# A change to a kernel

A Trainium2 kernel in raw Bass. Each change is traced through the code before it is run; then its result is given, and at the end why.

## The inputs

From the reference program:

~~~python
kernel_name = 'mk_xattn_ffn_d4_seqx_r8_d6fe4b'
~~~

The reference program's inputs, by name, type and shape:

~~~text
x: float32 [16, 56, 128]
ctx_1024: float32 [16, 1500, 128]
mask_BxS2_bk0: bool [16, 1500]
L0_xattn_Wq: float32 [128, 128]
L0_ffn_Wg: float32 [128, 8]
L0_ffn_bg: float32 [8]
L0_ffn_W1: float32 [8, 128, 512]
L0_ffn_b1: float32 [8, 512]
L0_ffn_W2: float32 [8, 512, 128]
L0_ffn_b2: float32 [8, 128]
L1_xattn_Wq1: float32 [128, 128]
L1_xattn_Wk1: float32 [128, 128]
L1_xattn_Wv1: float32 [128, 128]
L1_xattn_Wq2: float32 [128, 128]
L1_xattn_Wk2: float32 [128, 128]
L1_xattn_Wv2: float32 [128, 128]
L1_xattn_fc1_w: float32 [128, 128]
L1_xattn_fc1_b: float32 [128]
L1_xattn_fc2_w: float32 [128, 128]
L1_xattn_fc2_b: float32 [128]
L1_xattn_ln1_g: float32 [128]
L1_xattn_ln1_b: float32 [128]
L1_xattn_ln2_g: float32 [128]
L1_xattn_ln2_b: float32 [128]
L1_xattn_ln3_g: float32 [128]
L1_xattn_ln3_b: float32 [128]
L1_ffn_w_gate: float32 [384, 128]
L1_ffn_w_up: float32 [384, 128]
L1_ffn_w_down: float32 [128, 384]
L2_xattn_Wq: float32 [128, 1024]
L2_xattn_bq: float32 [1024]
L2_xattn_Wv: float32 [128, 1024]
L2_xattn_bv: float32 [1024]
L2_xattn_Wfc: float32 [1152, 128]
L2_xattn_bfc: float32 [128]
L2_xattn_gamma: float32 [128]
L2_xattn_beta: float32 [128]
L2_ffn_Win: float32 [128, 64]
L2_ffn_bin_: float32 [64]
L2_ffn_W1: float32 [64, 16]
L2_ffn_b1: float32 [64, 16]
L2_ffn_W2: float32 [64, 16]
L2_ffn_b2: float32 [64]
L2_ffn_Wout: float32 [64, 128]
L2_ffn_bout: float32 [128]
L3_xattn_W_Q: float32 [128, 128]
L3_xattn_b_Q: float32 [128]
L3_xattn_W_K: float32 [128, 128]
L3_xattn_b_K: float32 [128]
L3_xattn_W_V: float32 [128, 128]
L3_xattn_b_V: float32 [128]
L3_xattn_W_O: float32 [128, 128]
L3_xattn_b_O: float32 [128]
L3_ffn_router_w: float32 [128, 8]
L3_ffn_w1: float32 [8, 128, 512]
L3_ffn_b1: float32 [8, 512]
L3_ffn_w2: float32 [8, 512, 128]
L3_ffn_b2: float32 [8, 128]
L3_ffn_gamma: float32 [8, 128]
L3_ffn_beta: float32 [8, 128]
~~~

## The kernel

This version passes the check below. Parts that the changes do not touch are left out, as marked.

~~~python
from contextlib import ExitStack
import numpy as np
import concourse.bass as bass
from concourse import mybir
F32 = mybir.dt.float32
F32R = mybir.dt.float32r
I32 = mybir.dt.int32
U8 = mybir.dt.uint8
ALU = mybir.AluOpType
ACT = mybir.ActivationFunctionType
X_AXIS = mybir.AxisListType.X
XY_AXES = mybir.AxisListType.XY
BATCH, TOK, D = 16, 56, 128
PAIRS = BATCH // 2
HALF = 64
KEYS = 1500
CHUNK = 125
CHUNKS = KEYS // CHUNK
BANKS = 3
BANK_KEYS = KEYS // BANKS
HEADS = 16
# ... lines 22 to 30 left out
M2, INNER = 64, 16
NEG = -3.0e38
HALF_TOK = BATCH // 2 * TOK
SETS = 4
# ... lines 35 to 41 stand in the diff
        self.eng, self.sem, self.n, self.base = eng, sem, 0, 0
    def __call__(self, ins):
        self.n += 1
        ins.then_inc(self.sem, 1)
# ... lines 46 to 48 left out
def wait_for(eng, sem, count):
    if not (isinstance(count, int) and count == 0):
        eng.wait_ge(sem, count)
# ... lines 52 to 66 left out
def live(known, lag, total):
    return known is None or lag <= known < total + lag
class Stack:
# ... lines 70 to 72 left out
    def sem(self, ctx, name):
        sem = ctx.enter_context(self.nc.semaphore(f"{self.stage}_{name}"))
# ... lines 75 to 90 left out
    def sb(self, ctx, name, shape, dt=F32):
        return ctx.enter_context(self.nc.sbuf_tensor(f"{self.stage}_{name}", shape, dt))
# ... lines 93 to 101 left out
        chain(v.scalar_tensor_tensor(out=out, in0=tt, scalar=1.5, in1=out, op0=ALU.add, op1=ALU.mult))
def layer_norm(v, chain, dst, src, w, eps, ready=None):
    stats, mv, rstd, work = w
    for t in range(PAIRS):
        last = v.bn_stats(stats[:, t, :], src[:, t, :])
# ... lines 107 to 111 left out
    for t in range(PAIRS):
        last = v.tensor_scalar(dst[:, t, :], src[:, t, :], mv[:, t, 0:1], rstd[:, t:t + 1],
# ... lines 114 to 120 left out
class Kernel(Stack):
# ... lines 122 to 172 left out
    def local_attention(self, stage, self_keys, load_ahead=None):
        nc, t = self.nc, self.t
        self.stage = stage
        X, XN, ident, blockm, PS = self.X, self.XN, self.ident, self.blockm, self.PS
        scale = 1.0 / np.sqrt(8.0) if self_keys else 1.0 / np.sqrt(float(D))
        with ExitStack() as ctx:
# ... lines 179 to 182 left out
            S = self.sb(ctx, "S", [128, PAIRS, 128])
# ... lines 184 to 219 left out
            def _(pe):
# ... lines 221 to 223 left out
                for k in range(2):
# ... lines 225 to 227 left out
                    mm.then_inc(xt_ps, 1)
# ... lines 229 to 252 left out
                for k in range(2):
# ... lines 254 to 257 left out
                    mm.then_inc(o_ps, 1)
# ... lines 259 to 265 left out
            def _(act):
                act.wait_ge(fold_ps, 1)
                act.copy(fold[:, :], PS[:, 7, 0:128]).then_inc(fold_in, 1)
                for k in range(2):
                    act.wait_ge(xt_ps, k + 1)
                    act.copy(flat(XT)[:, 512 * k:512 * k + 512], PS[:, k, :]).then_inc(xt_in, 1)
# ... lines 272 to 276 left out
                for k in range(2):
                    act.wait_ge(pt_ps, k + 1)
                    act.copy(flat(PT)[:, 512 * k:512 * k + 512], PS[:, k, :]).then_inc(pt_in, 1)
                for k in range(2):
                    act.wait_ge(o_ps, k + 1)
                    act.copy(flat(OT)[:, 512 * k:512 * k + 512], PS[:, 2 + k, :]).then_inc(o_in, 1)
            @block.vector
            def _(v):
# ... lines 285 to 312 left out
                v.tensor_tensor(S[:, :, :], S[:, :, :], red[:, 0, :].unsqueeze(2).to_broadcast([128, PAIRS, 128]),
                                ALU.subtract).then_inc(s_ready, 1)
# ... lines 315 to 332 left out
    def moe(self, stage, final):
        nc, t = self.nc, self.t
        self.stage = stage
        X, XN, ident, PS = self.X, self.XN, self.ident, self.PS
        W1, W2 = (t["L3_ffn_w1"], t["L3_ffn_w2"]) if final else (t["L0_ffn_W1"], t["L0_ffn_W2"])
        B1 = t["b1T3"] if final else t["b1T0"]
        with ExitStack() as ctx:
# ... lines 340 to 397 left out
            def _(pe):
                pe.wait_ge(w_in, 16 * SETUP_DMAS)
                for k in range(2):
# ... lines 401 to 403 left out
                    mm.then_inc(xt_ps, 1)
# ... lines 405 to 459 left out
            def _(act):
                for k in range(2):
                    act.wait_ge(xt_ps, k + 1)
                    act.copy(flat(XT)[:, 512 * k:512 * k + 512], PS[:, k, :]).then_inc(xt_in, 1)
                for k in range(2):
                    act.copy(flat(XTh)[:, 512 * k:512 * k + 512], PS[:, k, :]).then_inc(xth_in, 1)
# ... lines 466 to 580 left out
    def gates(self, v, chain, logits, lg, red, G, l_ready, p_ready, final, bias):
        shape = [128, PAIRS, EXPERTS]
        wide = lambda r: r.unsqueeze(2).to_broadcast(shape)
        L, cand, best, L2, P, less = (lg[:, k, :, :] for k in range(6))
# ... lines 585 to 590 left out
        for k, (src, hit) in enumerate(((L, best), (L2, cand))):
# ... lines 592 to 651 left out
    def cross_attention(self, w, col, row, gb, cT, c, w_in, cT_in, c_in, load_features, load_keys,
# ... lines 653 to 655 left out
        X, XN, ident, PS = self.X, self.XN, self.ident, self.PS
        scale = 1.0 / float(np.sqrt(8.0))
        with ExitStack() as ctx:
# ... lines 659 to 663 left out
            P = [self.sb(ctx, f"P{s}", [128, KEYS]) for s in range(2)]
# ... lines 665 to 676 left out
            inv_in, kidx_in = self.sem(ctx, "inv_in"), self.sem(ctx, "kidx_in")
# ... lines 678 to 878 left out
    def quantised_ffn(self, WQ):
        nc, t = self.nc, self.t
        self.stage = "l1q"
        X, XN, ident, PS = self.X, self.XN, self.ident, self.PS
# ... lines 883 to 994 left out
    def unit_ffn(self):
        nc, t = self.nc, self.t
        self.stage = "l2f"
        X, XN, ident, PS = self.X, self.XN, self.ident, self.PS
# ... lines 999 to 1010 left out
            S = self.sb(ctx, "S", [128, PAIRS * 128])
# ... lines 1012 to 1089 left out
    def head_attention(self, stage, J, weights, padded):
# ... lines 1091 to 1093 left out
        with ExitStack() as whole:
            QP = self.sb(whole, "QP", [128, BATCH * ROWS])
# ... lines 1096 to 1100 left out
            heads = lambda g: QP[:, :].rearrange("p (b h q) -> p b h q", b=BATCH, h=HEADS)[
# ... lines 1102 to 1104 left out
            def load_context(sp, b):
                one = bass.ds(b, 1)
                sp.dma_start(cT[:, :], t["ctxT"][one].rearrange("a d k -> d (a k)")).then_inc(raw_in, 16)
                sp.dma_start(c[:, :].rearrange("k (c d) -> k c d", d=D), t["ctx_1024"][one].rearrange(
                    "a (c k) d -> k (a c) d", k=CHUNK)).then_inc(raw_in, 16)
# ... lines 1110 to 1118 left out
    def fold_heads(self, stage, J, scale, QP, CH, cout, wx, XT, heads, tokens, weights,
# ... lines 1120 to 1122 left out
        X, XN, ident, PS = self.X, self.XN, self.ident, self.PS
        query_out = weights.get("query_out")
        with ExitStack() as ctx:
# ... lines 1126 to 1135 left out
            (w_in, b_ps, b_in, wide_in, c_in, xn_ready, xt_ps, xt_in, q_ps, q_in, step, ql_ps) = (
                self.sem(ctx, n) for n in ("w_in", "b_ps", "b_in", "wide_in", "c_in", "xn_ready", "xt_ps",
# ... lines 1138 to 1143 left out
            def _(sp):
# ... lines 1145 to 1150 left out
                for k, name in enumerate(("wk", "woT", "bq", "bv")):
                    src = weights[name] if k < 2 else weights[name].partition_broadcast(128)
                    sp.dma_start(wide[:, k, :], src).then_inc(wide_in, 16)
                load_context(sp, 0)
            @block.tensor
            def _(pe):
# ... lines 1157 to 1165 left out
                for k in range(2):
# ... lines 1167 to 1169 left out
                    mm.then_inc(xt_ps, 1)
# ... lines 1171 to 1182 left out
            def queries(eng, n):
                dst = heads(n % 2)[:, :, n // 2, :]
                src = PS[:, 4 + n % 4, 0:HALF_TOK].rearrange("p (b q) -> p b q", q=TOK)
                return dst, src
            @block.scalar
            def _(act):
                for g in range(8):
# ... lines 1190 to 1192 left out
                    act.copy(dst, PS[:, g, :]).then_inc(b_in, 1)
                for k in range(2):
                    act.wait_ge(xt_ps, k + 1)
                    if query_out is not None:
                        act.copy(flat(XT)[:, 512 * k:512 * k + 512], PS[:, 2 + k, :])
                    act.copy(flat(XTh)[:, 512 * k:512 * k + 512], PS[:, 2 + k, :]).then_inc(xt_in, 1)
                act.wait_ge(c_in, 1)
                for n in range(0, 2 * HEADS, 2):
                    act.wait_ge(q_ps, n + 1)
                    dst, src = queries(act, n)
# ... lines 1203 to 1205 left out
            def _(v):
# ... lines 1207 to 1217 left out
                for g in range(4):
                    v.wait_ge(b_in, g + 1)
                    v.tensor_tensor(BHl[:, 512 * g:512 * g + 512], PS[:, g, :],
                                    BHh[:, 512 * g:512 * g + 512], ALU.subtract).then_inc(bl_in, 1)
                for k in range(2):
                    v.wait_ge(xt_in, k + 1)
                    v.tensor_tensor(flat(XTl)[:, 512 * k:512 * k + 512], PS[:, 2 + k, :],
                                    flat(XTh)[:, 512 * k:512 * k + 512], ALU.subtract).then_inc(xtl_in, 1)
                for n in range(1, 2 * HEADS, 2):
                    v.wait_ge(q_ps, n + 1)
                    dst, src = queries(v, n)
                    v.tensor_scalar(dst, src, scale, cq[:, n // 2:n // 2 + 1], ALU.mult, ALU.add
                                    ).then_inc(ql_ps, 1)
    def attend(self, stage, QP, QH, QL, padded, cT, c, raw_in, load_context):
        nc, t = self.nc, self.t
        self.stage = stage + "att"
        ident, PS = self.ident, self.PS
        with ExitStack() as ctx:
            cTh, cTl = (self.sb(ctx, n, [128, 2, KEYS], F32R) for n in ("cTh", "cTl"))
            cc = self.sb(ctx, "cc", [CHUNK, 2, CHUNKS, 2, D], F32R)
            P = [self.sb(ctx, f"P{s}", [128, KEYS]) for s in range(2)]
# ... lines 1239 to 1245 left out
            (high_in, split, split_step, q_in, e_ps, top_in, p_in, pn_in, pt_ps, hi_in, lo_in,
             o_ps, pair_in, single_in, inv_in, mask_in) = (self.sem(ctx, n) for n in (
# ... lines 1248 to 1254 left out
            LAG, BT = 4, BATCH_TILES
            UNROLL = 2 * BT
# ... lines 1257 to 1267 left out
            def bank(j):
# ... lines 1269 to 1285 left out
            def _(g):
                chain = Chain(g, split_step)
                def low_part(slot, k):
                    half = slice(k % 2 * (KEYS // 2), (k % 2 + 1) * (KEYS // 2))
                    some = slice(k % 2 * (CHUNKS // 2), (k % 2 + 1) * (CHUNKS // 2))
# ... lines 1291 to 1297 left out
                def split_query(n, m):
# ... lines 1299 to 1303 left out
                    g.tensor_tensor(QL[m % 2][:, :], QP[:, at], QH[m % 2][:, :], ALU.subtract).then_inc(q_in, 1)
# ... lines 1305 to 1321 left out
            def _(pe):
                def one(n, u, known):
# ... lines 1324 to 1346 left out
                    if live(known, back, TILES):
# ... lines 1348 to 1379 left out
                        if chunks[-1] == CHUNKS - 1:
                            mm.then_inc(o_ps, size)
                run_steps(pe, TILES, LAG, UNROLL, one)
            @block.scalar
            def _(act):
                def high_part(slot, k):
                    if k == 0:
                        act.copy(cTh[:, slot, :], cT[:, :]).then_inc(high_in, 1)
                    else:
                        act.copy(cc[:, slot, :, 0, :], c[:, :].rearrange("k (c d) -> k c d", d=D)
                                 ).then_inc(high_in, 1)
                def mask_part(slot):
                    act.activation(maskb[:, :], mask8[slot][:, :], ACT.Copy, scale=NEG).then_inc(mask_in, 1)
                def one(n, u, known):
                    s, s1 = u % 2, (u + 1) % 2
                    if live(known, 1, TILES):
                        u1 = (u - 1) % UNROLL
                        if known is None or known - 1 - place_free(u1) >= 0:
                            act.wait_ge(o_ps, n - place_free(u1))
# ... lines 1399 to 1403 left out
                    if live(known, 0, TILES):
                        act.wait_ge(top_in, n + 1)
                        if known is None or known >= 2:
                            act.wait_ge(pt_ps, 3 * n - 3)
                            act.wait_ge(inv_in, n - 1)
                        Pv = P[s][:, :].rearrange("p (b k) -> p b k", b=BANKS)
                        act.activation(Pv, Pv if padded else PS[:, 3 * s:3 * s + 3, 0:BANK_KEYS], ACT.Exp,
                                       bias=neg[:, s:s + 1], accum_out=total[:, s:s + 1]).then_inc(p_in, 1)
                    back, size, chunks = piece(u)
                    if size == 2 and chunks[0] > 0 and live(known, back, TILES):
                        a = (u - back) % UNROLL
                        act.wait_ge(o_ps, n - back + 2)
# ... lines 1416 to 1418 left out
                        else:
                            for j in range(2):
                                act.copy(QP[:, bass.ds((n - back + j) * 128, 128)],
                                         PS[:, bank(a), 128 - 128 * j:256 - 128 * j]).then_inc(pair_in, 1)
                    if padded and u % BT == BT - 1 and (known is None or known < TILES - BT):
                        act.wait_ge(mask_raw[1 - u // BT], n // UNROLL * 16 + 16 + 16 * (u // BT))
                        settle(act, self.passed)
                        mask_part(1 - u // BT)
                    if u % BT in (1, 3) and (known is None or known < TILES - BT):
                        b = n // BT
                        act.wait_ge(raw_in, 32 * b + 64)
                        if known is None or known >= BT:
                            act.wait_ge(e_ps if u % BT == 1 else o_ps, BT * b)
# ... lines 1432 to 1440 left out
            def _(v):
                def one(n, u, known):
                    s, s1 = u % 2, (u + 1) % 2
                    if live(known, 0, TILES):
                        v.wait_ge(e_ps, n + 1)
                        E = PS[:, 3 * s:3 * s + 3, 0:BANK_KEYS]
                        if padded:
# ... lines 1448 to 1456 left out
                            v.tensor_scalar(neg[:, s:s + 1], top[:, s:s + 1], -1.0, None,
                                            ALU.mult).then_inc(top_in, 1)
                        else:
                            v.tensor_reduce(neg[:, s:s + 1], E, XY_AXES, ALU.max, negate=True
                                            ).then_inc(top_in, 1)
# ... lines 1462 to 1469 left out
                    if live(known, 0, TILES):
                        v.wait_ge(p_in, n + 1)
                        v.reciprocal(inv[:, s:s + 1], total[:, s:s + 1]).then_inc(inv_in, 1)
                        v.wait_ge(inv_in, n + 1)
# ... lines 1474 to 1476 left out
                    if size == 1 and live(known, back, TILES):
                        v.wait_ge(o_ps, n - back + 1)
                        low = PS[:, bank((u - back) % UNROLL), 128:256]
                        v.tensor_copy(O[:, :], low).then_inc(o_low, 1)
                        v.wait_ge(o_low, (n - back + 1) // BT)
                        v.tensor_tensor(QP[:, bass.ds((n - back) * 128, 128)],
                                        PS[:, bank((u - back) % UNROLL), 0:128], O[:, :], ALU.add
                                        ).then_inc(single_in, 1)
                v.wait_ge(high_in, 1)
                v.tensor_tensor(cTl[:, 0, :], cT[:, :], cTh[:, 0, :], ALU.subtract).then_inc(split, 2)
                v.wait_ge(high_in, 2)
                v.tensor_tensor(cc[:, 0, :, 1, :], c[:, :].rearrange("k (c d) -> k c d", d=D),
                                cc[:, 0, :, 0, :], ALU.subtract).then_inc(split, 2)
                run_steps(v, TILES, LAG, UNROLL, one)
    def combine(self, stage, QP, CH, cout, wx, XT, heads, tokens, weights):
        nc, t = self.nc, self.t
        self.stage = stage + "comb"
        X, XN, ident, PS = self.X, self.XN, self.ident, self.PS
        query_out, norm = weights.get("query_out"), weights.get("norm")
        with ExitStack() as ctx:
# ... lines 1497 to 1509 left out
            def _(pe):
                for g in range(2):
# ... lines 1512 to 1514 left out
                    for h in range(HEADS):
                        mm = pe.matmul(z, CH[:, h, :], heads(g)[:, :, h, :],
# ... lines 1517 to 1534 left out
            def _(v):
# ... lines 1536 to 1539 left out
                if norm:
                    chain(v.tensor_copy(Z[:, :, :], zp))
                    layer_norm(v, chain, XN, Z, ln, 1e-5)
                    v.wait_ge(gb_in, 32)
                    self.affine(v, chain, XN, gb)
                    chain(v.tensor_tensor(X[:, :, :], X[:, :, :], XN[:, :, :], ALU.add))
                else:
                    chain(v.tensor_tensor(X[:, :, :], zp, X[:, :, :], ALU.add))
    def small_head_attention(self):
        t = self.t
        self.stage = "l3"
# ... lines 1551 to 1557 stand in the diff
    def attend_sets(self, OC, cout, WOS, wos_in):
        nc, t = self.nc, self.t
        self.stage = "l3att"
        X, XN, ident, PS = self.X, self.XN, self.ident, self.PS
        scale = 1.0 / float(np.sqrt(8.0))
        GROUPS = BATCH * SETS
        LAG, UNROLL = 5, 2 * SETS
        HROWS = SET_ROWS // 2
        ROWS17 = SETS * VCOLS
        with ExitStack() as ctx:
            QM = self.sb(ctx, "QM", [96 + BATCH, SETS * BATCH * TOK], F32R)
            Q3 = QM[0:96, :].rearrange("p (g b q) -> p g b q", g=SETS, b=BATCH)
            maskb = QM[96:96 + BATCH, 0:KEYS]
            QB = [self.sb(ctx, f"QB{s}", [99, SETS, SET_ROWS], F32R) for s in range(2)]
# ... lines 1572 to 1578 stand in the diff
            OB = self.sb(ctx, "OB", [SETS * VCOLS, SETS, SET_ROWS])
            BM = self.sb(ctx, "BM", [96, SETS])
            negm = self.sb(ctx, "negm", [HROWS, 2, 2])
            negs = self.sb(ctx, "negs", [HROWS, 2, 2, 3], F32R)
# ... lines 1583 to 1591 left out
            some = self.sb(early, "some", [BATCH, 2])
            somew = self.sb(early, "somew", [BATCH, 128])
            fcol = self.sb(early, "fcol", [128, BATCH])
# ... lines 1595 to 1610 stand in the diff
            ct_in = [self.sem(ctx, f"ct_in{s}") for s in range(2)]
            oc_in = self.sem(ctx, "oc_in")
            block = ctx.enter_context(nc.Block())
# ... lines 1614 to 1618 left out
            def _(sp):
# ... lines 1620 to 1633 left out
                one_row = lambda p, m: self.ones[0:p, 0:CHUNK].unsqueeze(1).to_broadcast([p, m, CHUNK])
                for s in range(2):
                    sp.dma_start(KS[s][97:99, :, :].bitcast(F32).rearrange("p g (c k) -> p (g c) k", k=CHUNK),
                                 one_row(2, SETS * CHUNKS)).then_inc(ones_in, 16)
# ... lines 1638 to 1640 left out
                def remap(b):
# ... lines 1642 to 1649 left out
                    for g in range(SETS):
                        for r, src, done in ((0, kh, kh_in), (1, kh, kh_in), (2, kl, kl_in)):
                            sp.wait_ge(done, BANKS * b + BANKS)
                            sp.dma_start(KS[s][32 * r:32 * r + 32, g, :].bitcast(F32),
                                         src[32 * g:32 * g + 32, :].bitcast(F32)).then_inc(ks_in[s][g], 16)
                def extract(b):
                    sp.wait_ge(o_in, SETS * (b + 1))
                    for h in range(SETS):
                        rows = slice(VCOLS * h, VCOLS * h + VCOLS)
                        sp.dma_start(OC[rows, b, :, :], OB[rows, :, TOK * h:TOK * h + TOK]
                                     ).then_inc(oc_in, 16)
# ... lines 1661 to 1667 stand in the diff
                                sp.dma_start(WOS[at:at + 8, :, :], t["L3_xattn_W_O"].rearrange(
                                    "(g h j) d -> h j g d", g=SETS, h=SETS)[h]).then_inc(wos_in, 16)
                    else:
                        extract(b - 1)
                    if b + 2 < BATCH:
                        sp.wait_ge(v_ps, BANKS * (b + 1))
# ... lines 1674 to 1679 left out
            def project_keys(pe, s, i, bank):
                pe.matmul(PS[:, bank, 0:BANK_KEYS], wk[:, :], cT[s][:, BANK_KEYS * i:BANK_KEYS * i + BANK_KEYS],
                          start=True, stop=True).then_inc(k_ps, 1)
            def project_values(pe, s, i, bank):
                for j in range(4):
                    at = CHUNK * (4 * i + j)
                    mm = pe.matmul(PS[0:CHUNK, bank, 128 * j:128 * j + 128], cT[s][:, at:at + CHUNK], wv[:, :],
                                   start=True, stop=True)
                mm.then_inc(v_ps, 1)
            @block.tensor
            def _(pe):
                pe.wait_ge(w_in, 48)
                pe.wait_ge(ct_in[0], 16)
                for i in range(BANKS):
                    project_keys(pe, 0, i, i)
                for i in range(BANKS):
                    project_values(pe, 0, i, 3 + i)
                for k in range(2):
                    pe.wait_ge(xn_ready, k + 1)
                    for j in range(4):
                        mm = pe.transpose(PS[:, 6 + k, 128 * j:128 * j + 128], XN[:, 4 * k + j, :], ident[:, :])
                    mm.then_inc(xt_ps, 1)
                pe.wait_ge(q_w_in, 16 * (3 + 3 * SETS + 3))
                pe.wait_ge(kl_in, 1)
# ... lines 1704 to 1712 left out
                def one(n, u, known):
                    b = n // SETS
                    def rows(half):
                        s, g = u // SETS, u % SETS
                        if half == 0:
                            pe.wait_ge(ks_in[s][g], n // UNROLL * 48 + 48)
                        if half == 0 and g == 0:
                            pe.wait_ge(mask_in[s], n // UNROLL * 16 + 16)
                            if known == 0:
                                pe.wait_ge(ones_in, 64)
                        if half == 0:
                            pe.wait_ge(qb_in, n + 1)
                        if known is None or known + half > 0:
                            pe.wait_ge(top_in, 2 * n + half)
                        for i in range(BANKS):
                            if i == 2 and half == 0:
                                if g > 0 and live(known, 1, GROUPS - SETS):
                                    pe.wait_ge(kl_in, b * BANKS + BANKS + g)
                                if g == 0 and live(known, 8, GROUPS):
                                    pe.wait_ge(inv_in, (n - SETS) // SETS)
# ... lines 1733 to 1736 left out
                        mm.then_inc(sr_ps, 1)
                    def turned(part):
                        s, g = (u - 1) % UNROLL // SETS, (u - 1) % SETS
                        if part == 0:
                            pe.wait_ge(m_in, n)
                            thirds = (n - 1) // SETS * BANKS + (BANKS, None, BANKS + 1, BANKS + 2)[g] if g != 1 else 0
                        if known is None or known - 1 + part > 0:
                            pe.wait_ge(p_in, 2 * n - 2 + part)
# ... lines 1745 to 1751 stand in the diff
                        mm.then_inc(st_ps, 1)
                    def maxima():
                        if known is None or known >= 3:
                            pe.wait_ge(o_in, n - 2)
                        pe.wait_ge(negs_in, n)
# ... lines 1757 to 1759 left out
                        mm.then_inc(t_ps, 1)
                    def values(chunks):
                        s, g = (u - 2) % UNROLL // SETS, (u - 2) % SETS
                        if chunks[0] == 0:
                            pe.wait_ge(m_in, n - 1)
                            if known is None or known >= 4:
                                pe.wait_ge(o_in, n - 3)
                            pe.wait_ge(vl_in, (n - 2) // SETS * BANKS + BANKS)
                        parts = 1 if chunks[0] < PART else 2
                        pe.wait_ge(pl_in, 2 * n - 4 + parts)
                        if parts == 1:
                            pe.wait_ge(p_in, 2 * n - 2)
# ... lines 1772 to 1781 stand in the diff
                                               start=first, stop=last)
                        if last:
                            mm.then_inc(o_ps, 1)
                    if live(known, 2, GROUPS):
                        values((0, 1, 2, 3))
                    if live(known, 1, GROUPS):
                        maxima()
                    if live(known, 0, GROUPS):
                        rows(0)
                    if live(known, 1, GROUPS):
                        turned(0)
                    if live(known, 2, GROUPS):
                        values((4, 5, 11))
                    if live(known, 0, GROUPS):
                        rows(1)
                    if live(known, 1, GROUPS):
                        turned(1)
                    if live(known, 2, GROUPS):
                        values((6, 7, 8, 9, 10))
                    g, more = u % SETS, known is None or known < GROUPS - SETS
                    if g < BANKS and more:
                        if g == 0:
                            pe.wait_ge(ct_in[1 - u // SETS], (b + 1) // 2 * 16 + 16)
                        pe.wait_ge(top_in, 2 * n + 2)
                        project_keys(pe, 1 - u // SETS, g, 2)
                    if g == 3 and live(known, 7, GROUPS):
                        if known is None or known < GROUPS:
                            pe.wait_ge(top_in, 2 * n + 2)
                        pe.wait_ge(oc_in, n // SETS * (16 * SETS))
                        pe.matmul(PS[0:ROWS17, 2, 0:SET_ROWS], SEL[:, :, :].rearrange("p h c -> p (h c)"),
                                  OC[:, bass.ds((n - SETS) // SETS, 1), :, :].rearrange("p b g q -> p (b g q)"),
                                  start=True, stop=True).then_inc(den_ps, 1)
                    if g >= 2 and more:
                        pe.wait_ge(p_in, 2 * n)
                        project_values(pe, 1 - u // SETS, g - 2, 5)
                    if g == 0 and (known is None or SETS <= known < GROUPS):
                        pe.wait_ge(p_in, 2 * n)
                        project_values(pe, u // SETS, 2, 5)
                run_steps(pe, GROUPS, LAG, UNROLL, one, peeled=1)
            def high_keys(act, b, i, bank):
                act.wait_ge(k_ps, b * BANKS + i + 1)
                act.activation(kh[:, BANK_KEYS * i:BANK_KEYS * i + BANK_KEYS], PS[:, bank, 0:BANK_KEYS],
                               ACT.Identity, bias=bk[:, 0:1]).then_inc(kh_in, 1)
            heads = lambda s, i: VS[s][:, 4 * i:4 * i + 4, :, :].rearrange(
                "p k g (h c) -> p (k g h) c", c=VCOLS)
            def values_out(act, b, s, i, bank):
# ... lines 1828 to 1835 stand in the diff
                act.copy(maskf[:, :], mask8[:, :]).then_inc(maskf_in, 1)
                act.wait_ge(w_in, 48)
                for i in range(BANKS):
                    high_keys(act, 0, i, i)
                act.wait_ge(cleared, 1)
                values_out(act, 0, 0, 0, 3)
                for k in range(2):
                    act.wait_ge(xt_ps, k + 1)
                    act.copy(flat(XT)[:, 512 * k:512 * k + 512], PS[:, 6 + k, :]).then_inc(xt_in, 1)
                for i in range(1, BANKS):
                    values_out(act, 0, 0, i, 3 + i)
                for n in range(2 * SETS):
                    act.wait_ge(t2_in, n + 1)
                    act.copy(queries(n), wide(t2[n % 2][:, :])).then_inc(qh_in, 1)
                def one(n, u, known):
                    b = n // SETS
                    s = (u - 1) % 2
                    def powers(part):
                        act.wait_ge(st_ps, 2 * n - 1 + part)
                        if part == 0 and (known is None or known >= 3):
                            act.wait_ge(o_ps, n - 2)
# ... lines 1857 to 1865 stand in the diff
                        if a % SETS == 0 and (known is None or known - 2 >= SETS):
                            act.wait_ge(oc_in, (n - 2) // SETS * (16 * SETS))
                        act.copy(OB[:, a % SETS, :], PS[0:SETS * VCOLS, 6 + u % 2, 0:SET_ROWS]
# ... lines 1869 to 1876 stand in the diff
                    if g < BANKS and more:
                        if g == 0:
                            for x in range(SETS):
                                act.wait_ge(ks_in[u // SETS][x], n // UNROLL * 48 + 48)
# ... lines 1881 to 1883 left out
                    if g == 0 and (known is None or SETS <= known < GROUPS):
                        values_out(act, b, u // SETS, 2, 5)
                run_steps(act, GROUPS, LAG, UNROLL, one, peeled=1)
            @block.gpsimd
            def _(g):
                chain = Chain(g, self.sem(ctx, "built"))
                ones = lambda s: VS[s][:, :, :, :].rearrange("p k g (h c) -> p (k g h) c", c=VCOLS)[
                    :, :, VCOLS - 1:VCOLS].bitcast(F32)
# ... lines 1892 to 1898 stand in the diff
                    rows = BM[32 * r:32 * r + 32, :]
                    chain(g.affine_select(out=rows, in_=rows, compare_op=ALU.is_ge, fill=0.0, base=0,
                                          pattern=[[-8, SETS]], channel_multiplier=1))
                    chain(g.affine_select(out=rows, in_=rows, compare_op=ALU.is_ge, fill=0.0, base=7,
                                          pattern=[[8, SETS]], channel_multiplier=-1))
# ... lines 1904 to 1913 stand in the diff
                                    ).then_inc(q3_in, 1)
                def block_queries(b, s, x):
                    g.tensor_tensor(
# ... lines 1917 to 1938 stand in the diff
                        block_queries(b + 1, 1 - u // SETS, x)
                    if live(known, 1, GROUPS):
# ... lines 1941 to 1948 stand in the diff
                chain = Chain(v, step)
                def low_keys(b, i, bank):
                    at = slice(BANK_KEYS * i, BANK_KEYS * i + BANK_KEYS)
# ... lines 1952 to 1957 stand in the diff
                chain(v.tensor_scalar(some[:, 1:2], some[:, 0:1], -1.0, 1.0, ALU.mult, ALU.add))
                v.tensor_copy(somew[:, :], some[:, 1:2].to_broadcast([BATCH, 128])).then_inc(some_in, 1)
                v.tensor_scalar(maskb[:, :], maskf[:, :], some[:, 1:2], HIDDEN, ALU.mult, ALU.mult
                                ).then_inc(maskb_in, 1)
                for i in range(BANKS):
# ... lines 1963 to 1967 left out
                def scaled(n):
# ... lines 1969 to 1971 left out
                    v.scalar_tensor_tensor(
                        out=wide(t2[n % 2][:, :]), in0=wide(PS[0:96, 6 + n % 2, 0:HALF_TOK]),
                        scalar=bq3[:, n // 2:n // 2 + 1],
                        in1=fcol[0:96, 8 * (n % 2):8 * (n % 2) + 8].unsqueeze(2).to_broadcast([96, 8, TOK]),
# ... lines 1976 to 1981 stand in the diff
                    if g > 0 and live(known, 1, GROUPS - SETS):
# ... lines 1983 to 1988 stand in the diff
                        a = (u - 1) % UNROLL
# ... lines 1990 to 1995 stand in the diff
                                        ALU.max, negate=True).then_inc(top_in, 1)
                    if g == 0 and live(known, 8, GROUPS):
                        v.wait_ge(inv_in, (n - SETS) // SETS)
                        settle(v, self.passed)
                        on = OC[:, bass.ds((n - UNROLL) // SETS, 1), :, :].rearrange("p b g q -> p (b g) q")
                        v.tensor_tensor(on, on, inv[:, :, :], ALU.mult).then_inc(on_in, 1)
                    if live(known, 0, GROUPS):
                        v.wait_ge(sr_ps, 2 * n + 2)
                        v.tensor_reduce(negm[:, u % 2, 1:2], PS[0:HROWS, 0:3, 0:BANK_KEYS], XY_AXES,
                                        ALU.max, negate=True).then_inc(top_in, 1)
                        v.wait_ge(top_in, 2 * n + 2)
                        if known is None or known >= 2:
                            v.wait_ge(t_ps, n - 1)
                        v.tensor_copy(negs[:, u % 2, :, 1], negm[:, u % 2, :]).then_inc(nh_in, 1)
# ... lines 2010 to 2021 stand in the diff
        nc = self.nc
        self.stage = "l3comb"
        X, ident, PS = self.X, self.ident, self.PS
        with ExitStack() as ctx:
# ... lines 2026 to 2033 left out
            def _(pe):
                for h in range(2):
                    for g in range(SETS):
                        mm = pe.matmul(PS[:, 4 + h, 0:HALF_TOK], WOS[:, g, :], OC[:, 8 * h:8 * h + 8, g, :],
# ... lines 2038 to 2074 left out
def xattn_ffn_layers(nc, t, out):
    k = Kernel(nc, t, out)
    with ExitStack() as ctx:
        k.stage = "all"
        k.passed = k.sem(ctx, "passed")
        k.X, k.XN = k.sb(ctx, "X", [128, PAIRS, D]), k.sb(ctx, "XN", [128, PAIRS, D])
# ... lines 2081 to 2084 left out
        k.PS = ctx.enter_context(nc.psum_tensor("PS", [128, 8, 512], F32))
# ... lines 2086 to 2132 left out
~~~

## The check

Each version is built for the chip and then run in the instruction-level simulator with its race detector on. The run must end, and the outputs must be finite and agree with the reference within bounds. A version can fail by a data race, a semaphore race, a deadlock, NaN or inf, wrong values, a read of memory that it has not written, or a refusal by the build. The simulator fills memory that was never written with NaN and refuses most reads of bytes that still belong to an earlier tile.

## Change 1, to the kernel above

~~~diff
--- before.py
+++ after.py
@@ -35,7 +35,7 @@
 SET_ROWS = HEADS // SETS * TOK
 VCOLS = 17
 PART = CHUNKS // 2
-SPLIT = PART - 1
+HALVED = CHUNKS - 1
 HIDDEN = -2.0 ** 126
 class Chain:
     def __init__(self, eng, sem):
@@ -1551,7 +1551,7 @@
         with ExitStack() as whole:
             OC = self.sb(whole, "OC", [SETS * VCOLS, BATCH, SETS, TOK])
             cout = self.sb(whole, "cout", [128, 1])
-            WOS = self.sb(whole, "WOS", [SETS * VCOLS, SETS, D])
+            WOS = self.XN[0:SETS * VCOLS, 0:SETS, :]
             wos_in = self.sem(whole, "wos_in")
             self.attend_sets(OC, cout, WOS, wos_in)
             self.join_sets(OC, cout, WOS)
@@ -1572,7 +1572,6 @@
             KS = [self.sb(ctx, f"KS{s}", [99, SETS, KEYS], F32R) for s in range(2)]
             VS = [self.sb(ctx, f"VS{s}", [CHUNK, CHUNKS, SETS, SETS * VCOLS], F32R) for s in range(2)]
             cT = [self.sb(ctx, f"cT{s}", [128, KEYS]) for s in range(2)]
-            VF = self.sb(ctx, "VF", [CHUNK, 64, 8])
             SEL = self.sb(ctx, "SEL", [ROWS17, SETS, VCOLS])
             inv = self.sb(ctx, "inv", [ROWS17, SETS, TOK])
             kh, kl = (self.sb(ctx, n, [128, KEYS], F32R) for n in ("kh", "kl"))
@@ -1595,16 +1594,16 @@
             ln = self.norm_scratch(early)
             early.close()
             P = [self.sb(ctx, f"P{s}", [CHUNK, CHUNKS, SET_ROWS]) for s in range(2)]
-            PH, PL = ([self.sb(ctx, f"{n}{s}", [CHUNK, 2, SPLIT, SET_ROWS], F32R) for s in range(2)]
+            PH, PL = ([self.sb(ctx, f"{n}{s}", [CHUNK, HALVED, SET_ROWS], F32R) for s in range(2)]
                       for n in ("PH", "PL"))
             (w_in, q_w_in, mask_raw, ones_in, cleared, xn_ready, step, maskf_in, some_in, f_ps, fcol_in,
              xt_ps, xt_in, q_ps, t2_in, qh_in, q3_in, maskb_in) = (self.sem(ctx, n) for n in (
                  "w_in", "q_w_in", "mask_raw", "ones_in", "cleared", "xn_ready", "step", "maskf_in",
                  "some_in", "f_ps", "fcol_in", "xt_ps", "xt_in", "q_ps", "t2_in", "qh_in", "q3_in",
                  "maskb_in"))
-            (k_ps, kh_in, kl_in, v_ps, vh_in, vf_in, vl_in, den_ps, inv_in, on_in, qb_in, sr_ps, top_in, nh_in, negs_in, t_ps, m_in,
+            (k_ps, kh_in, kl_in, v_ps, vh_in, vl_in, wos_clear, den_ps, inv_in, on_in, qb_in, sr_ps, top_in, nh_in, negs_in, t_ps, m_in,
              st_ps, p_in, ph_in, pl_in, o_ps, o_in) = (self.sem(ctx, n) for n in (
-                 "k_ps", "kh_in", "kl_in", "v_ps", "vh_in", "vf_in", "vl_in", "den_ps", "inv_in", "on_in", "qb_in", "sr_ps", "top_in", "nh_in",
+                 "k_ps", "kh_in", "kl_in", "v_ps", "vh_in", "vl_in", "wos_clear", "den_ps", "inv_in", "on_in", "qb_in", "sr_ps", "top_in", "nh_in",
                  "negs_in", "t_ps", "m_in", "st_ps", "p_in", "ph_in", "pl_in", "o_ps", "o_in"))
             mask_in = [self.sem(ctx, f"mask_in{s}") for s in range(2)]
             ks_in = [[self.sem(ctx, f"ks_in{s}{g}") for g in range(SETS)] for s in range(2)]
@@ -1661,7 +1660,7 @@
                 remap(0)
                 for b in range(BATCH):
                     if b == 0:
-                        sp.wait_ge(cleared, 1)
+                        sp.wait_ge(wos_clear, 1)
                         for h in range(SETS):
                             for r in range(2):
                                 at = VCOLS * h + 8 * r
@@ -1745,7 +1744,7 @@
                         for k in range(PART):
                             if k == 4 and part == 0 and g != 1 and (
                                     known is None or known - 1 < GROUPS - (SETS if g else 0)):
-                                pe.wait_ge(vf_in, thirds)
+                                pe.wait_ge(vl_in, thirds)
                             at = CHUNK * (PART * part + k)
                             mm = pe.matmul(PS[0:CHUNK, 3 + k // 2, SET_ROWS * (k % 2):SET_ROWS * (k % 2) + SET_ROWS],
                                            KS[s][:, g, at:at + CHUNK], QB[s][:, g, :], start=True, stop=True)
@@ -1772,10 +1771,10 @@
                         out = PS[0:SETS * VCOLS, 6 + u % 2, 0:SET_ROWS]
                         for k in chunks:
                             first, last = k == 0, k == CHUNKS - 2
-                            if k % PART < SPLIT:
-                                pe.matmul(out, VS[s][:, k, g, :], PH[u % 2][:, k // PART, k % PART, :],
+                            if k < HALVED:
+                                pe.matmul(out, VS[s][:, k, g, :], PH[u % 2][:, k, :],
                                           start=first, stop=False)
-                                mm = pe.matmul(out, VS[s][:, k, g, :], PL[u % 2][:, k // PART, k % PART, :],
+                                mm = pe.matmul(out, VS[s][:, k, g, :], PL[u % 2][:, k, :],
                                                start=False, stop=last)
                             else:
                                 mm = pe.matmul(out, VS[s][:, k, g, :].bitcast(F32), P[u % 2][:, k, :],
@@ -1828,8 +1827,6 @@
                 src = PS[0:CHUNK, bank, :].rearrange("p (x j) -> p x j", j=8)
                 act.wait_ge(v_ps, b * BANKS + i + 1)
                 act.copy(heads(s, i)[:, :, 0:8], src).then_inc(vh_in, 1)
-                act.wait_ge(vl_in, b * BANKS + i)
-                act.copy(VF[:, :, :], src).then_inc(vf_in, 1)
             @block.scalar
             def _(act):
                 act.wait_ge(mask_raw, 16)
@@ -1857,9 +1854,10 @@
                         act.activation(
                             P[s][:, PART * part:PART * part + PART, :].rearrange("p (i j) r -> p i (j r)", j=2),
                             PS[0:CHUNK, 3:6, 0:2 * SET_ROWS], ACT.Exp).then_inc(p_in, 1)
-                    def high_part():
-                        act.wait_ge(p_in, 2 * n - 1)
-                        act.copy(PH[s][:, 0, :, :], P[s][:, 0:SPLIT, :]).then_inc(ph_in, 1)
+                    def high_part(part):
+                        some = slice(PART * part, min(PART * part + PART, HALVED))
+                        act.wait_ge(p_in, 2 * n - 1 + part)
+                        act.copy(PH[s][:, some, :], P[s][:, some, :]).then_inc(ph_in, 1)
                     def outputs():
                         a = (u - 2) % UNROLL
                         act.wait_ge(o_ps, n - 1)
@@ -1869,8 +1867,9 @@
                                  ).then_inc(o_in, 1)
                     if live(known, 1, GROUPS):
                         powers(0)
-                        high_part()
+                        high_part(0)
                         powers(1)
+                        high_part(1)
                     if live(known, 2, GROUPS):
                         outputs()
                     g, more = u % SETS, known is None or known < GROUPS - SETS
@@ -1892,7 +1891,6 @@
                 chain(g.memset(ones(0), 1.0))
                 chain(g.memset(ones(1), 1.0))
                 chain(g.memset(negs[:, :, :, :].bitcast(F32), 1.0))
-                chain(g.memset(WOS[:, :, :], 0.0))
                 chain(g.memset(SEL[:, :, :], 0.0))
                 chain(g.memset(BM[:, :], 1.0))
                 for r in range(3):
@@ -1904,10 +1902,6 @@
                 chain(g.affine_select(out=SEL[:, :, :], in_=SEL[:, :, :], compare_op=ALU.not_equal, fill=1.0,
                                       base=1 - VCOLS, pattern=[[-VCOLS, SETS], [0, VCOLS]], channel_multiplier=1))
                 g.sem_inc(cleared, 1)
-                def low_values(b, s, i):
-                    g.wait_ge(vf_in, b * BANKS + i + 1)
-                    g.tensor_tensor(heads(s, i)[:, :, 8:16], VF[:, :, :], heads(s, i)[:, :, 0:8], ALU.subtract
-                                    ).then_inc(vl_in, 1)
                 def low_queries(n):
                     g.wait_ge(qh_in, n + 1)
                     g.tensor_tensor(queries(n)[32:64], wide(t2[n % 2][32:64, :]), queries(n)[32:64], ALU.subtract
@@ -1917,22 +1911,15 @@
                         QB[s][0:96, x, :].rearrange("p (h q) -> p h q", q=TOK),
                         Q3[0:96, x, bass.ds(b, 1), :].to_broadcast([96, SETS, TOK]),
                         BM[:, :].unsqueeze(2).to_broadcast([96, SETS, TOK]), ALU.mult).then_inc(qb_in, 1)
-                for i in range(BANKS):
-                    low_values(0, 0, i)
-                g.wait_ge(vl_in, BANKS)
                 for n in range(2 * SETS):
                     low_queries(n)
                 g.wait_ge(q3_in, 2 * SETS)
                 for x in range(SETS):
                     block_queries(0, 0, x)
+                g.wait_ge(xt_ps, 2)
+                g.memset(WOS, 0.0).then_inc(wos_clear, 1)
                 def one(n, u, known):
                     b, x = n // SETS, u % SETS
-                    if x == 3 and live(known, 1, GROUPS - SETS):
-                        low_values(b + 1, 1 - u // SETS, 0)
-                    if x == 0 and live(known, 1, GROUPS - SETS):
-                        low_values(b, u // SETS, 1)
-                    if x == 1 and (known is None or SETS < known < GROUPS):
-                        low_values(b, u // SETS, 2)
                     if known is None or known < GROUPS - SETS:
                         g.wait_ge(sr_ps, 2 * n)
                         settle(g, self.passed)
@@ -1941,8 +1928,9 @@
                         s = (u - 1) % 2
                         for part in range(2):
                             g.wait_ge(ph_in, 2 * n - 1 + part)
-                            g.tensor_tensor(PL[s][:, part, :, :], P[s][:, PART * part:PART * part + SPLIT, :],
-                                            PH[s][:, part, :, :], ALU.subtract).then_inc(pl_in, 1)
+                            some = slice(PART * part, min(PART * part + PART, HALVED))
+                            g.tensor_tensor(PL[s][:, some, :], P[s][:, some, :], PH[s][:, some, :],
+                                            ALU.subtract).then_inc(pl_in, 1)
                 run_steps(g, GROUPS, LAG, UNROLL, one, peeled=1)
             @block.vector
             def _(v):
@@ -1952,6 +1940,10 @@
                     v.wait_ge(kh_in, b * BANKS + i + 1)
                     v.scalar_tensor_tensor(out=kl[:, at], in0=PS[:, bank, 0:BANK_KEYS], scalar=bk[:, 0:1],
                                            in1=kh[:, at], op0=ALU.add, op1=ALU.subtract).then_inc(kl_in, 1)
+                def low_values(b, s, i, bank):
+                    v.wait_ge(vh_in, b * BANKS + i + 1)
+                    v.tensor_tensor(heads(s, i)[:, :, 8:16], PS[0:CHUNK, bank, :].rearrange("p (x j) -> p x j", j=8),
+                                    heads(s, i)[:, :, 0:8], ALU.subtract).then_inc(vl_in, 1)
                 layer_norm(v, chain, XN, X, ln, 1e-5, xn_ready)
                 v.wait_ge(maskf_in, 1)
                 chain(v.tensor_reduce(some[:, 0:1], maskf[:, :], X_AXIS, ALU.min))
@@ -1976,6 +1968,8 @@
                         op0=ALU.add, op1=ALU.mult).then_inc(t2_in, 1)
                 for n in range(2 * SETS):
                     scaled(n)
+                    if n < BANKS:
+                        low_values(0, 0, n, 3 + n)
                 v.wait_ge(cleared, 1)
                 def one(n, u, known):
                     b, g = n // SETS, u % SETS
@@ -1983,6 +1977,7 @@
                         low_keys(b + 1, g - 1, 2)
                     if g == 0 and live(known, 8, GROUPS):
                         v.wait_ge(den_ps, (n - SETS) // SETS)
+                        wait_for(v, on_in, (n - UNROLL) // SETS)
                         v.reciprocal(inv[:, :, :].rearrange("p g q -> p (g q)"), PS[0:ROWS17, 2, 0:SET_ROWS]
                                      ).then_inc(inv_in, 1)
                     if live(known, 1, GROUPS):
@@ -1990,6 +1985,12 @@
                         v.wait_ge(t_ps, n)
                         v.tensor_copy(QB[a // SETS][96:99, a % SETS, :],
                                       PS[0:3, 6 + a % 2, 256:256 + SET_ROWS]).then_inc(m_in, 1)
+                    if g == 3 and live(known, 1, GROUPS - SETS):
+                        low_values(b + 1, 1 - u // SETS, 0, 5)
+                    if g == 0 and live(known, 1, GROUPS - SETS):
+                        low_values(b, u // SETS, 1, 5)
+                    if g == 1 and (known is None or SETS < known < GROUPS):
+                        low_values(b, u // SETS, 2, 5)
                     if live(known, 0, GROUPS):
                         v.wait_ge(sr_ps, 2 * n + 1)
                         v.tensor_reduce(negm[:, u % 2, 0:1], PS[0:HROWS, 0:3, 0:BANK_KEYS], XY_AXES,
@@ -2010,12 +2011,6 @@
                         v.wait_ge(nh_in, n + 1)
                         v.tensor_tensor(negs[:, u % 2, :, 2], negm[:, u % 2, :], negs[:, u % 2, :, 1],
                                         ALU.subtract).then_inc(negs_in, 1)
-                    if live(known, 1, GROUPS):
-                        s = (u - 1) % 2
-                        v.wait_ge(p_in, 2 * n)
-                        if known is None or known >= 3:
-                            v.wait_ge(o_ps, n - 2)
-                        v.tensor_copy(PH[s][:, 1, :, :], P[s][:, PART:PART + SPLIT, :]).then_inc(ph_in, 1)
                 run_steps(v, GROUPS, LAG, UNROLL, one, peeled=1)
                 v.wait_ge(on_in, BATCH)
     def join_sets(self, OC, cout, WOS):
~~~

### Trace

1. Hunks in order.
 - `SPLIT` (5) goes and `HALVED` = 11 comes.
 - `WOS` becomes `self.XN[0:68, 0:4, :]`.
 - `VF` goes.
 - `PH`/`PL` become `[125, 11, 224]`.
 - `vf_in` goes and `wos_clear` comes.
 - SP waits `wos_clear` instead of `cleared`.
 - PE's `turned` waits `vl_in` instead of `vf_in`.
 - `values` splits every k < 11.
 - `values_out` loses the `VF` copy and its `vl_in` wait.
 - ACT makes both parts of `PH`.
 - GpSimd loses the `WOS` clear from setup and loses `low_values`. It gains `xt_ps >= 2` and the clear of the new `WOS`, and its `PL` slices change.
 - VectorE gains `low_values` reading PSUM banks 3 to 5, gains an `on_in` wait, and loses the `PH` copy with waits `p_in 2n` and `o_ps n-2`.

2. Space: `PH`/`PL` grow from 10 to 11 rows of 224 fp32, 896 bytes each, 3584 for four. `VF` returns 64·8·4 = 2048 and `WOS` returns 4·128·4 = 2048. The sum shrinks by 512 bytes.

3. Does the alias of XN clear live data? XN is written by `layer_norm` on VectorE and read by `pe.transpose(... XN[:, 4 * k + j, :] ...)`, with `xt_ps` raised after each four. GpSimd issues `g.wait_ge(xt_ps, 2)` before `g.memset(WOS, 0.0)`. The transposes themselves waited `xn_ready`, so both the earlier writes and the reads are ordered. The Trainium skill's TensorE page has matmuls complete in program order, so the second count covers all eight transposes. SP's loads wait `wos_clear, 1`, raised by the memset itself. The printed part of `join_sets` binds X, ident and PS, not XN. The dtype and [68, 4, 128] shape match the old tensor. Ordered.

4. Can SP's new wait lock the queue? `wos_clear` comes after `low_queries` and `block_queries(0, 0, x)`, which need setup loads, `qh_in` and `q3_in`. No printed producer of those follows the `WOS` loads on SP. `remap(0)` is already issued by then. No cycle appears.

5. Setup on VectorE: after `scaled(0)`, `low_values(0, 0, 0, 3)` waits `vh_in >= 1`; n=1 and 2 wait for 2 and 3. ACT issues `values_out` for bank 3, then the two `XT` copies, then banks 4 and 5, before its `t2_in` loop. `scaled(0)` needs `XT`, which ACT makes without any `t2`. ACT no longer waits `vl_in`, so all three counts arrive. `heads(s, i)[:, :, 8:16]` is disjoint from the ones in column 16, and column 0:8 is read only after `vh_in`. Only one tensor input is in PSUM, which is legal for VectorE.

6. Who protects banks 3 and 4 at the first `turned`, n=1? `thirds` is waited only at k=4, bank 5. The step starts with `pe.wait_ge(m_in, n)`, and `m_in` = 1 comes from VectorE after its whole setup. The Trainium skill's PSUM page states that VectorE's queue is strict FIFO, so the three low parts precede it, and bank 5 also waits `vl_in >= 3`. Closed.

7. Steady bank 5, batch 0 to 1. The PE projects i=0 at the end of n=2.
 - VectorE at n=3 runs `low_values(1, 1, 0, 5)`, waiting `vh_in >= 4` and raising `vl_in` to 4. PE `turned` at n=3 has g=2, `thirds` = 0+4.
 - i=1 is projected at the end of n=3, read by VectorE at n=4 (`vl_in` 5); the PE at n=4 has g=3, `thirds` = 5.
 - i=2 is projected at the end of n=4, read at n=5 (6); the PE at n=5 has g=0, `thirds` = 3+3 = 6.
 - At n=6, g=1 has no wait and no new projection since n=5.

 Each PE write follows the VectorE read, and each VectorE read follows ACT's through `vh_in`. ACT's Exp over banks 3:6 follows `st_ps`, hence the PE wait.

8. Last trips: i=0 at n=59 passes `1 <= 59 < 61`, i=1 at n=60 passes, i=2 at n=61 passes `4 < 61 < 64`; total `vl_in` is 48. The PE's guards use n-1 < 60 for g of 2 or 3 and < 64 for g=0, so the last waits are 47 at n=60 and 48 at n=61. `values` for group 60 needs 48 at n=62. Counts agree.

9. Could VectorE's wait on `vh_in` deadlock? At n=3 it waits for ACT's end of step 2, which needs the PE's end of step 2 (`p_in >= 4`, `top_in` from VectorE step 2). The PE at step 3 issues `maxima` and `rows(0)` before `turned`, while `m_in` is raised before `low_values` on VectorE. Nothing in that chain asks VectorE for a later instruction.

10. `PH`: `high_part(0)` covers 0:6 after `p_in` 2n-1, and `high_part(1)` covers 6:11 after 2n. GpSimd waits `ph_in` 2n-1 and 2n, now all from ACT in order. Reuse: `powers(0)` waits `o_ps n-2` from n=3, so group 0 is consumed before group 2 takes its slot. The PE reached `values` only after `pl_in`, so GpSimd's reads of that slot are over too.

11. `values((4, 5, 11))`: chunk 5 is now split, within `PL` part 0, covered by `pl_in >= 2n-3`. Chunk 11 still reads P after `p_in 2n-2`. The last is k=10, whose low matmul carries stop and `o_ps`. Eleven split chunks and one full give twelve.

12. What did the removed VectorE waits protect? `QB[96:99]` for a slot eight groups old is rewritten after `t_ps n`, past its PE readers. `inv` is overwritten by `reciprocal` after its own earlier multiply; the added `on_in` wait asks 0 at n=8 and 1 at n=12, and the multiply at n=8 raised 1. At n=68 it asks 15, already raised at n=64. The wait is met and orders that overwrite.

13. `VS` reuse: ACT writes batch b+1's high columns at the end of step 4b+2, after `o_ps >= 4b+1`, so batch b-1 is done; VectorE's low columns follow through `vh_in`. For n=2, the other buffer is fresh.

14. The early tiles under P: their readers include VectorE setup, before `m_in`, and GpSimd's `low_queries`, before `qb_in`, both waited by the PE before the first `st_ps`.

15. Some neighbouring lines, including ACT's loop call for projected values, are left out, so a stray use of a removed name cannot be excluded. The riskiest new access is VectorE's read of bank 5 against the PE's next writes; `pe.wait_ge(vl_in, thirds)` closes it with matching counts on all trips. No fault is met on the printed lines, so a pass is expected.

Verdict before the run: it passes the check (chance of passing: 84 in 100).

### Result

The version passed the check.

## Why change 1 passed

A near version failed with a data race:

~~~text
RaceCondition: Single-core race (core 0)
WRITE(l3att_inv) without proper synchronization with prior op READ(l3att_inv) which is DVE instruction #1855, but this WRITE is only synchronized with DVE instructions through #1854.
Prior Instruction I-10537 : DVE TensorTensor out=[dt.float32@l3_OC_set+3136:[[3584, 68], [1, 224]]] in=[dt.float32@l3_OC_set+3136:[[3584, 68], [1, 224]], dt.float32@l3att_inv_set:[[224, 68], [1, 224]]] op=AluOpType.mult  update:S[l3att_on_in]++1
Current Instruction I-10539 : DVE Reciprocal wait:S[l3att_den_ps]>=16 out=[dt.float32@l3att_inv_set:[[224, 68], [1, 224]]] in=[dt.float32@PS_set+1024:[[4096, 68], [1, 224]]]  update:S[l3att_inv_in]++1
~~~

From that version to this one:

~~~diff
--- before.py
+++ after.py
@@ -1978,4 +1978,5 @@
                     if g == 0 and live(known, 8, GROUPS):
                         v.wait_ge(den_ps, (n - SETS) // SETS)
+                        wait_for(v, on_in, (n - UNROLL) // SETS)
                         v.reciprocal(inv[:, :, :].rearrange("p g q -> p (g q)"), PS[0:ROWS17, 2, 0:SET_ROWS]
                                      ).then_inc(inv_in, 1)
~~~

The tightest place is `inv`, rewritten by `v.reciprocal(inv...` after an earlier multiply read it. In the kernel before the change, the `PH` copy came later in each VectorE step. At n=64 it still ran, and its `ph_in` led through `pl_in`, `o_ps`, `o_in`, `oc_in` and `den_ps` back to the reciprocal at n=68.

The change moves that copy to ACT. At n=64 `live(known, 0, GROUPS)` is false and the `m_in` copy stands before the multiply, so no printed VectorE increment follows the multiply until n=68.

The near version lacks the added wait. Its message names exactly this pair: the multiply `I-10537`, DVE instruction #1855, reads `l3att_inv`, and reciprocal `I-10539`, with `den_ps` at 16, is ordered only through #1854, likely the `m_in` copy. `den_ps` 16 is (68-4)/4, so n=68.

`wait_for(v, on_in, (n - UNROLL) // SETS)` asks 15 there, which the multiply at n=64 raises. The deciding rule is in the message: program order on VectorE alone does not count as synchronization.

The new access that the trace ranked riskiest, `low_values` on bank 5, is held by `pe.wait_ge(vl_in, thirds)`, with 47 at n=60 and 48 at n=61.

On a chip. No chip run of this version is shown, and a pass in the simulator leaves that open.

The trace in hindsight. The forecast was right. Step 12 decided it: its counts recompute as 0 at n=8, 1 at n=12 and 15 at n=68; the 1 and the 15 are each raised by the preceding multiply. It closed the risk by the added wait, without tracing that the moved `PH` copy had been the old protection. Step 15 ranked bank 5 first, while the near version's run points to `inv`.



Steps 3, 4, 14 and 15 rested partly on left-out lines: the rest of `join_sets`, the setup loads, the early tiles and part of ACT's projected-value calls. The pass settles those doubts for the simulator.

To carry over. When a change moves an instruction off an engine, check whether its completion increment also ordered that engine's earlier reads before a later overwrite, especially in the last trips where other instructions are switched off.
